# A change to a kernel

A Trainium2 kernel in raw Bass. Each change is traced through the code before it is run; then its result is given, and at the end why.

## The inputs

From the reference program:

~~~python
kernel_name = 'mk_vit_tower_cls_d1_tok_img256_r4_f965d7'
~~~

The reference program's inputs, by name, type and shape:

~~~text
x: float32 [32, 64, 64, 3]
cls_tok: float32 [1, 1, 64]
L0_tok_fc0_w: float32 [3, 32]
L0_tok_fc0_b: float32 [32]
L0_tok_sw0: float32 [32, 32, 20, 20]
L0_tok_cw0: float32 [32, 32]
L0_tok_cb0: float32 [32]
L0_tok_sw1: float32 [32, 32, 20, 20]
L0_tok_cw1: float32 [32, 32]
L0_tok_cb1: float32 [32]
L0_tok_sw2: float32 [32, 32, 20, 20]
L0_tok_cw2: float32 [32, 32]
L0_tok_cb2: float32 [32]
L0_tok_sw3: float32 [32, 32, 20, 20]
L0_tok_cw3: float32 [32, 32]
L0_tok_cb3: float32 [32]
L0_tok_fc1_w: float32 [32, 64]
L0_tok_fc1_b: float32 [64]
L0_tok_fc2_w: float32 [64, 1]
L0_tok_fc2_b: float32 [1]
L0_attn_w_qkv: float32 [64, 192]
L0_attn_b_qkv: float32 [192]
L0_attn_w_proj: float32 [64, 64]
L0_attn_b_proj: float32 [64]
L0_ffn_gate_w: float32 [64, 64]
L0_ffn_lattice_weights: float32 [64, 64, 64]
L0_ffn_out_w: float32 [64, 64]
L0_ffn_out_b: float32 [64]
L0_ffn_ln_g: float32 [64]
L0_ffn_ln_b: float32 [64]
~~~

## The kernel

This version passes the check below. Parts that the changes do not touch are left out, as marked.

~~~python
# ... lines 1 to 3 stand in the diff
NIMG, GRID, CH, MODES, LAYERS = 32, 64, 32, 20, 4
FC = 64
RI = 2
B4 = 4
NG = 4
GIMG = B4 * NG
PASSES = NIMG // GIMG
PIX = GRID * GRID
BANK = 512
KYG = MODES // B4
KXD = MODES // B4
MIXB = KYG * KXD
KOUT = RI * MODES
Q = 32
OCT = 8
NOCT = GIMG // OCT
ROUNDS = GIMG // 2
SPW = KYG * KOUT
N_MIX = (MIXB + 3) // 4
SETS = 2
RING = 5
SLOT = [0, 1, 2, 3, 4]
LAST = MODES - B4
FB = 4
EXPAND_AT = 4
BIAS = CH
DH0 = CH + 1
EH0 = DH0 + KOUT
TABLE = EH0 + 4 * Q
TOK = GRID + 1
HEADS, HD = 8, 8
EXPERTS, TOPK = 64, 6
RADIUS = 32
EH = EXPERTS // 2
EPS = 1e-5
NT = NIMG * TOK
# ... lines 40 to 44 left out
VH = HD + 1
LW = EXPERTS + 2
SENTINEL = -3.0e38
LB = 8
# ... lines 49 to 71 left out
class Count:
    def __init__(self, sem, per_turn, unit=1, credit=0):
        self.sem, self.stride, self.unit, self.credit = sem, per_turn * unit, unit, credit
class Steps:
    def __init__(self, eng):
        self.eng, self.turn = eng, 0
    def wait(self, count, done):
        value = self.turn * count.stride + done * count.unit + count.credit
        if value > 0:
            self.eng.wait_ge(count.sem, value)
    def next(self):
        self.turn += 1
def vit_kernel(nc, coords_w, coords_c, expand0, fc0_t, tables, spec_w, fc1_w, fc1_b, fc2_w, fc2_b,
# ... lines 85 to 87 left out
    ctx = ExitStack()
    with ctx:
        def sb(name, shape, dt=F32):
            return ctx.enter_context(nc.sbuf_tensor(name, shape, dt))
# ... lines 92 to 98 stand in the diff
        MIXED = sb("MIXED", [128, MIXB * 128])
        S0 = sb("S0", [128, NOCT * SPW])
        work, spec_mem = WORK[:], SPEC[:].rearrange("p a b c -> p (a b c)")
        pieces = [SW[:, i] for i in range(RING)]
        XP = work[:, 0:4096].rearrange("p (s h u c v) -> p s h u c v", s=4, h=2, c=CH, v=2)
        Z = [work[:, at:at + 1024].rearrange("p (y c v) -> p y c v", c=CH, v=2) for at in (8192, 9216, 6144, 7168)]
        COORDS = work[:, 8192:10240].rearrange("p (s h u c v) -> p s h u c v", s=NOCT, h=2, c=CH, v=2)
        ZC = work[:, 0:2048].rearrange("p (s y c v) -> p s y c v", s=NOCT, c=CH, v=2)
        G = work[:, 0:8192].rearrange("p (s b h o v) -> p s b h o v", s=2, b=B4, o=CH, v=2)
        MODE = [m.rearrange("p (y k o) -> p y k o", y=2, o=2 * CH)
                for m in (work[:, 8192:8192 + 2 * MODES * CH], spec_mem[:, 0:2 * MODES * CH])]
        FH = work[:, 4096:8192].rearrange("p (r n) -> p r n", n=BANK)
        HO = work[:, 8192:10240].rearrange("p (a b) -> p a b", a=4)
        DW = sb("DW", [128, 2, 2 * Q])
        EW = sb("EW", [128, 3 * GRID])
        ident = sb("ident", [128, 128])
        TABLES = sb("TABLES", [128, LAYERS, TABLE])
        E0 = sb("E0", [128, OCT, 128])
        F0 = sb("F0", [CH, OCT, Q])
        W0 = sb("W0", [128, OCT, CH])
        W1 = sb("W1", [128, FC])
        B1 = sb("B1", [128, 1])
        W2 = sb("W2", [128, CH])
        B2 = sb("B2", [128, 1])
        WQKVZ, WP = sb("WQKV", [128, 3 * GRID]), sb("WP", [GRID, GRID])
        WQKV = WQKVZ[0:GRID]
        BQK, BV, BP = sb("BQK", [GRID, 2]), sb("BV", [TOK, GRID]), sb("BP", [TOK, GRID])
        GATE, WO, OB = sb("GATE", [GRID, EXPERTS]), sb("WO", [128, GRID]), sb("OB", [TOK, GRID])
        LNG, LNB = sb("LNG", [TOK, GRID]), sb("LNB", [TOK, GRID])
        HM = sb("HM", [GRID, HEADS])
        OUTSIDE = sb("OUTSIDE", [TOK, TOK])
        BAND4 = sb("BAND4", [TOK, 4 * TOK])
        T1 = work[:, 0:5120].rearrange("p (s a b) -> p s a b", s=2, a=KOUT)
        TR = work[:, 5120:10240].rearrange("p (r a b c) -> p r a b c", r=2, a=B4, b=MODES)
        PSALL = ctx.enter_context(nc.psum_tensor("PSALL", [128, 8, BANK], F32))
        PS = [PSALL[:, i, :] for i in range(8)]
        w_bank, spec_bank, mix_bank = PS[0:4], PS[4:6], PS[6:8]
        first_consts, consts = sem("columns_dft_loaded"), sem("consts_loaded")
        psum_zeroed, ring_zeroed = sem("psum_zeroed"), sem("weights_ring_zeroed")
        NF = GIMG * FB // 2
        xp_ready, c_full = Count(sem("pixels_on_partitions"), GIMG), Count(sem("columns_full"), ROUNDS)
        z_ready = Count(sem("rows_on_partitions"), GIMG)
        sp_full, sp_ready = Count(sem("sp_full"), ROUNDS), Count(sem("sp_ready"), ROUNDS)
        mix_full, mix_ready = Count(sem("mix_full"), N_MIX), Count(sem("mix_ready"), N_MIX)
        piece_used = Count(sem("weights_piece_used"), KYG, credit=KYG - 1)
        piece_in = [Count(sem(f"weights_piece_loaded{i}"), SLOT.count(i), unit=64) for i in range(RING)]
# ... lines 145 to 152 stand in the diff
        xw_in, xc_in = Count(sem("coords_pixels_loaded"), 1, unit=16), Count(sem("coords_loaded"), 1, unit=16)
        fc1_full, fc1_ready = Count(sem("fc1_full"), NF), Count(sem("fc1_ready"), NF)
        fc2_full, fc2_ready = Count(sem("fc2_full"), GIMG), Count(sem("fc2_ready"), GIMG)
        ho_out = Count(sem("hidden_stored"), NG, unit=128)
        arena = X[:].rearrange("p g b q c w -> p (g b q c w)")
# ... lines 158 to 164 left out
        V = T1[0:TOK, 0].rearrange("p a b -> p (a b)")[:, 0:NIMG * HEADS * VH].rearrange("p (b h e) -> p b h e", b=NIMG, h=HEADS)
# ... lines 166 to 169 left out
        KMZ = sw_mem[:, 8320:8320 + 2 * HEADS * CT].rearrange("p (r h t) -> p r h t", r=2, h=HEADS)
        KM = KMZ[0:GRID]
        HT = HEADS * TOK
        PR = sw_mem[0:TOK, 0:4 * HT].rearrange("p (r h t) -> p r h t", r=4, h=HEADS)
        PTZ = sw_mem[:, 4 * HT:6 * HT].rearrange("p (r h t) -> p r h t", r=2, h=HEADS)
# ... lines 175 to 179 left out
        SC = XC[0:TOK].rearrange("p b c w -> p (b c w)").rearrange("p (b e) -> p b e", b=NIMG)
# ... lines 181 to 184 left out
        LT = modes_mem[:, 0:NT]
        PARTS3 = sw_mem[:, 0:NT].bitcast(BF16).rearrange("p (g t) -> p g t", g=2)
        REST = sw_mem[:, 6 * HT + 1024:6 * HT + 1024 + 2 * NT].rearrange("p (g t) -> p g t", g=2)
        WE = spec_mem[:, 0:EXPERTS // 2 * GRID].rearrange("p (e d) -> p e d", d=GRID)
        SEL = sw_mem[:, 6 * HT:6 * HT + 1024].bitcast(BF16).rearrange("p (e n) -> p e n", n=128)
        SQ = T1[0:TOK].rearrange("p s a b -> p (s a b)")[:, 0:NIMG * GRID].rearrange("p (b d) -> p b d", b=NIMG)
        M8 = spec_mem[0:TOK, 2560:2560 + NIMG * 8].rearrange("p (b e) -> p b e", b=NIMG)
        smx = sb("smx", [TOK, NIMG, HEADS])
        emx = sb("emx", [TOK, NIMG, HEADS])
        rden = sb("rden", [TOK, NIMG, HEADS])
        st = sb("st", [TOK, 4, NIMG])
        h_in, last_h_in, tail_w = sem("tokens_loaded"), sem("last_tokens_loaded"), sem("tail_weights_loaded")
        middle_h_in, wide_zeroed = sem("middle_tokens_loaded"), sem("qkv_rows_zeroed")
        hidden_tokens = hid_scr.rearrange("p g b (h w) -> h (p g b) w", w=GRID)
        keys_zeroed, probs_zeroed = sem("lower_keys_zeroed"), sem("lower_probabilities_zeroed")
        we_in, sel_ready, zeros_set = sem("expert_weights_loaded"), sem("selector_ready"), sem("part_zeros_set")
        nv_full, nv_ready, em_ready, nw_ready = sem("outside_full"), sem("outside_ready"), sem("exp_max_ready"), sem("outside_weighed")
# ... lines 202 to 230 left out
        def straight(eng, d, x):
            at = 64 * x + RI * B4 * d
# ... lines 233 to 235 left out
        def tail_sync(sp):
            sp.dma_start(H[1:TOK, NIMG - B4:], hidden_tokens[:, NIMG - B4:]).then_inc(last_h_in, 16)
# ... lines 238 to 246 left out
        def tail_tensor(pe):
# ... lines 248 to 287 left out
            def scores(b):
# ... lines 289 to 295 left out
                if b % BC == 0:
                    pe.wait_ge(km_ready, HEADS * (b // BC + 1))
# ... lines 298 to 315 left out
            def values(b):
# ... lines 317 to 319 left out
                for h in range(HEADS):
                    at, v = (b % BC * HEADS + h) * VH, (b * HEADS + h) * VH
# ... lines 322 to 434 left out
        def tail_scalar(act):
            act.wait_ge(tail_w, 16 * TAIL_LOADS)
            def feature_rows(c, rows, done):
                act.wait_ge(yt_full, done + c + 1)
                nc.scalar.copy(YT[0:rows, c * CT:(c + 1) * CT], PS[c % 2][0:rows, 0:CT]).then_inc(yt_ready, 1)
# ... lines 440 to 475 left out
            def gate_logits_out(c):
                act.wait_ge(lg_full, c + 1)
                if c == 0:
                    act.wait_ge(km_ready, HEADS * NC)
                nc.scalar.copy(LG[:, c * BC:(c + 1) * BC, 0:EXPERTS],
                               (PS[7] if c < 2 else PS[1])[0:TOK, 0:BC * EXPERTS].rearrange("p (b e) -> p b e", b=BC)).then_inc(lg_ready, 1)
            def high_part(c):
                t = slice(c * CT, (c + 1) * CT)
                act.wait_ge(st_full, c + 1)
                nc.scalar.copy(PARTS3[0:3 * EH, :, t], PSALL[0:3 * EH, 6:8, 0:CT]).then_inc(high_ready, 1)
# ... lines 486 to 489 left out
            for i in range(TAIL_STEPS):
# ... lines 491 to 495 left out
                if 1 <= i <= NIMG:
# ... lines 497 to 499 left out
                    if b % BC == BC - 1:
                        a = slice(b - BC + 1, b + 1)
                        nc.scalar.activation(emx[:, a], smx[:, a], ACT.Exp, scale=-1.0).then_inc(em_ready, 1)
# ... lines 503 to 543 left out
        def tail_pool(pool):
            pool.wait_ge(tail_w, 16 * TAIL_LOADS)
            def square(n, k):
                a = slice(k * LB, (k + 1) * LB)
                pool.wait_ge(centred, n * LK + k + 1)
                nc.gpsimd.tensor_tensor(Y[:, a, 1, :] if n < 2 else SQ[:, a], TMP[:, a], TMP[:, a], ALU.mult).then_inc(squared, 1)
            pool.wait_ge(mix_full.sem, PASSES * LAYERS * mix_full.stride)
# ... lines 551 to 562 left out
            def weigh_outside(c):
                a = slice(c * BC, (c + 1) * BC)
                pool.wait_ge(em_ready, c + 1)
                nc.gpsimd.tensor_tensor(NV[:, a].rearrange("p b (h e) -> p (b h) e", h=HEADS),
                                        NV[:, a].rearrange("p b (h e) -> p (b h) e", h=HEADS),
                                        emx[:, a].rearrange("p b h -> p (b h)").unsqueeze(2).broadcast_to([TOK, BC * HEADS, HD]),
                                        ALU.mult).then_inc(nw_ready, 1)
# ... lines 570 to 628 left out
        def tail_vector(dve):
# ... lines 630 to 636 left out
            def rows(x, n):
# ... lines 638 to 643 left out
            def variances(squares, n, k):
# ... lines 645 to 647 left out
                nc.vector.tensor_scalar(st[:, 1, a], st[:, 1, a], 1.0 / GRID, EPS, ALU.mult, ALU.add).then_inc(var_ready, 1)
# ... lines 649 to 653 left out
            def first_norm(k):
                a = deviations(0, k)
                nc.vector.tensor_tensor(Y[:, a, 0, :], TMP[:, a], over(st[:, 3, a]), ALU.mult).then_inc(y_ready, 1)
            def in_head(m):
                if m in (9, 10):
                    if m == 9:
                        dve.wait_ge(fc1_full.sem, fc1_full.stride + GIMG)
# ... lines 661 to 667 left out
            def tail():
# ... lines 669 to 673 left out
                for c in range(NC):
# ... lines 675 to 682 left out
                    nc.vector.tensor_tensor(V[:, c * BC:(c + 1) * BC, :, 0:HD],
                                            heads(PS[4][0:TOK, 0:BC * GRID].rearrange("p (b d) -> p b d", b=BC)),
                                            heads(rows(BV[:], BC)), ALU.add).then_inc(v_ready, 1)
                def attended(c):
# ... lines 687 to 694 left out
                    nc.vector.tensor_tensor(heads(O[:, a, :]), heads(O[:, a, :]),
                                            inverse.unsqueeze(2).broadcast_to([TOK, BC * HEADS, HD]), ALU.mult).then_inc(o_ready, 1)
# ... lines 697 to 702 left out
                def choice(k, step):
# ... lines 704 to 709 left out
                    if step == 1:
                        link(nc.vector.tensor_tensor(SC[:, a], LG[:, a, 0:EXPERTS],
                                                     M8[:, a, 0:1].broadcast_to([TOK, LB, EXPERTS]), ALU.subtract))
                        dve.sem_inc(le_ready, 1)
# ... lines 714 to 724 left out
                    if step in (7, 8):
# ... lines 726 to 728 left out
                        nc.vector.tensor_tensor(SC3[k % 2][:, :, g], SC[:, a, g * EH:(g + 1) * EH].unsqueeze(2).broadcast_to(thrice),
                                                st[:, 3, a].unsqueeze(2).unsqueeze(3).broadcast_to(thrice), ALU.mult).then_inc(sc_ready, 1)
# ... lines 731 to 735 left out
                for i in range(TAIL_STEPS):
                    if i < NIMG:
# ... lines 738 to 740 left out
                        nc.vector.tensor_tensor(
                            PR[:, i % 4].rearrange("p (a h) t -> p a (h t)", a=2), SPR[i % 2][0:TOK],
                            BAND4[:].unsqueeze(1).broadcast_to([TOK, 2, 4 * TOK]), ALU.mult).then_inc(s_ready, 1)
                        dve.wait_ge(s_ready, i + 1)
                        nc.vector.reduce_max(smx[:, i, :], PR[:, i % 4], AX.X).then_inc(max_ready, 1)
# ... lines 746 to 749 left out
                    if i >= LN_STEP:
                        k, step = (i - LN_STEP) // LB, (i - LN_STEP) % LB
                        a, past = slice(k * LB, (k + 1) * LB), slice((k - 1) * LB, k * LB)
                        if k < LK and step == 0:
                            dve.wait_ge(pj_ready, (k + 1) * LB // BC)
                            nc.vector.reduce_sum(st[:, 0, a], H[:, a], AX.X).then_inc(sum_ready, 1)
                        if k < LK and step == 1:
                            dve.wait_ge(sum_ready, k + 1)
                            nc.vector.tensor_scalar(st[:, 0, a], st[:, 0, a], 1.0 / GRID, None, ALU.mult).then_inc(mean_ready, 1)
# ... lines 759 to 761 left out
                        if k < LK and step == 5:
                            dve.wait_ge(squared, LK + k + 1)
                            nc.vector.reduce_sum(st[:, 1, a], Y[:, a, 1, :], AX.X).then_inc(square_sum_ready, 1)
                        if k < LK and step == 6:
                            dve.wait_ge(square_sum_ready, k + 1)
                            nc.vector.tensor_scalar(st[:, 1, a], st[:, 1, a], 1.0 / GRID, EPS, ALU.mult, ALU.add).then_inc(var_ready, 1)
# ... lines 768 to 770 left out
                        if 0 < k <= LK and step in (1, 2):
                            at = slice((k - 1) * LB + (step - 1) * BC, (k - 1) * LB + step * BC)
# ... lines 773 to 776 left out
                    if i == CHOICE_AT - 1:
                        dve.wait_ge(ho_out.sem, PASSES * ho_out.stride)
# ... lines 779 to 793 left out
                def finish_last(k):
                    variances(SQ, 2, k)
                    a = deviations(2, k)
                    nc.vector.tensor_tensor(TMP[:, a], TMP[:, a], over(st[:, 3, a]), ALU.mult).then_inc(ln_ready, 1)
# ... lines 798 to 828 left out
        def _(sp):
            def load_coords(p):
                sp.dma_start(COORDS.rearrange("p s h u c v -> p (s h u c v)"), coords_w[p]).then_inc(xw_in.sem, 16)
                sp.dma_start(XC[:].rearrange("p b c w -> p (b c w)"), coords_c[p]).then_inc(xc_in.sem, 16)
# ... lines 833 to 839 left out
            turn, passes = Steps(sp), Steps(sp)
            def load_piece(kxd, layer):
# ... lines 842 to 846 left out
                for j in range(B4):
# ... lines 848 to 851 left out
            def load_modes(n, count):
                for x in range(2):
                    sp.dma_start(MODE[n % 2][64 * x:64 * x + KOUT].rearrange("p y k o -> p y (k o)"),
                                 spec_scr[n].rearrange("d (s y x) m -> (d s) x y m", y=2, x=2)[:, x]).then_inc(count.sem, 16)
            def layer(p, l):
# ... lines 857 to 862 left out
                turn.wait(mix_ready, N_MIX)
                for n in range(1, NG):
                    sp.dma_start(spec_scr[n].rearrange("x j m -> j x m"),
                                 MIXED[n:128:NG].rearrange("j (x m) -> j x m", x=KXD)).then_inc(stored[n].sem, 16)
# ... lines 867 to 873 stand in the diff
                    load_piece(kxd, l)
            load_pieces(0)
            for p in range(PASSES):
# ... lines 877 to 883 stand in the diff
                        load_pieces((l + 1) % LAYERS)
                for n in range(NG):
                    if p == PASSES - 1 and n == 1:
                        sp.wait_ge(ho_out.sem, ho_out.stride)
                        sp.dma_start(H[0:1], cls_rows).then_inc(h_in, 16)
                        sp.dma_start(H[1:TOK, 0:GIMG], hidden_tokens[:, 0:GIMG]).then_inc(h_in, 16)
                    if p == PASSES - 1 and n == NG - 1:
                        sp.wait_ge(ho_out.sem, ho_out.stride + 128 * n)
                        sp.dma_start(H[1:TOK, GIMG:NIMG - B4], hidden_tokens[:, GIMG:NIMG - B4]).then_inc(middle_h_in, 16)
                    passes.wait(fc2_ready, B4 * (n + 1))
                    for d in range(4):
                        for q in range(2):
                            sp.dma_start(
                                hid_scr[p, n].rearrange("b (j q d n) -> q d j b n", j=2, q=2, d=4)[q, d],
                                HO[Q * d:Q * d + 2, :, 256 * q:256 * q + 256]).then_inc(ho_out.sem, 16)
                passes.next()
            sp.wait_ge(ho_out.sem, PASSES * NG * 128)
            tail_sync(sp)
# ... lines 902 to 908 stand in the diff
            turn, cols, passes, firsts = Steps(pe), Steps(pe), Steps(pe), Steps(pe)
            def dft_columns(banks, pixels):
                for i in range(2):
                    for h in range(2):
                        for j in range(2):
                            for p in range(4):
                                m = pe.matmul(banks[p][64 * j:64 * j + 64, 256 * i:256 * i + 256], DW[Q * p:Q * p + Q, h, :],
                                              pixels[Q * p:Q * p + Q, i, h, 4 * j:4 * j + 4].rearrange("p u c v -> p c u v"),
                                              start=(h == 0), stop=(h == 1), skip_group_check=True, tile_position=(Q * p, 64 * j))
                return m
            def columns(r):
                cols.wait(xp_ready, 2 * r + 2)
                if r == 1:
                    turn.wait(x_ready, 0)
                elif r:
                    cols.wait(z_ready, 2 * r)
                s = 2 * r % 4
                dft_columns(w_bank if r else PS[4:8], XP[:, s:s + 2]).then_inc(c_full.sem, 1)
            def dft_rows(l, bank, at, z):
                for kyg in range(KYG):
                    m = pe.matmul(bank[:, at + kyg * KOUT:at + kyg * KOUT + 128],
                                  z[:, 2 * kyg:2 * kyg + 2].rearrange("p y c v -> p (y c v)"), TABLES[:, l, DH0:DH0 + 128],
                                  start=True, stop=True)
                return m
            def rows(l, k):
                r = k // 2
                cols.wait(z_ready, max(k + 1, 2))
                if k % 2 == 0:
                    if r < 2:
                        turn.wait(g_ready, 0)
# ... lines 939 to 949 left out
            def first_columns_dft():
                firsts.wait(xw_in, 1)
                dft_columns(PS[4:8], COORDS).then_inc(c0_full.sem, 1)
# ... lines 953 to 963 left out
            def first_expand(r):
                if r == 0:
                    firsts.wait(s0_ready, 1)
                    firsts.wait(w0_ready, 1)
                if r >= 2:
                    turn.wait(sp_ready, r - 1)
                for i in range(2 * r, 2 * r + 2):
                    m = pe.matmul(PS[2 + r % 2][:, i % 2 * SPW:(i % 2 + 1) * SPW], E0[:, i % OCT, :],
                                  S0[:, i // OCT * SPW:(i // OCT + 1) * SPW], start=True, stop=True)
# ... lines 973 to 975 left out
            def mix():
                for blk in range(MIXB):
# ... lines 978 to 980 left out
                    if kyg == 0:
                        turn.wait(piece_in[SLOT[kxd]], SLOT[:kxd + 1].count(SLOT[kxd]))
                    if blk % 4 == 0 and job >= 2:
                        turn.wait(mix_ready, job - 1)
                    for q in range(B4):
                        c = (4 * kyg + q) * CH
                        m = pe.matmul(mix_bank[job % 2][32 * q:32 * q + RI * GIMG, (blk % 4) * 128:(blk % 4 + 1) * 128],
                                      SPEC[:, kyg, 4 * kxd + q, :], pieces[SLOT[kxd]][:, :, c:c + CH],
                                      start=True, stop=True, tile_position=(0, 32 * q))
                    if kyg == KYG - 1:
                        m.then_inc(piece_used.sem, 1)
                    if blk % 4 == 3 or blk == MIXB - 1:
                        if kyg == KYG - 1:
                            m = pe.matmul(mix_bank[job % 2][32 * q:32 * q + RI * GIMG, (blk % 4) * 128:(blk % 4 + 1) * 128],
# ... lines 995 to 1087 stand in the diff
                first_rows(s)
            for r in range(ROUNDS):
                first_expand(r)
            for p in range(PASSES):
                layer(p, 0)
                turn.next()
                for l in range(1, LAYERS):
                    layer(p, l)
# ... lines 1096 to 1101 stand in the diff
                            k = 2 * m0 + d // 2
                            if d == 0 and m0 == 0 and p + 1 < PASSES:
                                firsts.wait(z0_ready, NOCT)
                            if d % 2 == 0 and k >= 2:
                                passes.wait(fc1_ready, k - 1)
                            for j in range(2):
                                m = pe.matmul(PS[4 + d][FC * j:FC * (j + 1), :], W1[Q * d:Q * d + Q, :],
                                              X[Q * d:Q * d + Q, m0 // B4, m0 % B4, 2 * j:2 * j + 2].rearrange("p q c w -> p (q c w)"),
                                              start=True, stop=True, tile_position=(Q * d, FC * j))
                            if d % 2:
                                m.then_inc(fc1_full.sem, 1)
                    if m0:
                        if m0 >= 3:
                            passes.wait(fc2_ready, m0 - 2)
                        passes.wait(fc1_ready, 2 * m0)
                        for i in range(FB):
                            m = pe.matmul(PS[(m0 - 1) % 2][32 * i:32 * i + 32, :], W2[:], FH[:, (m0 - 1) % 2 * FB + i, :],
                                          start=True, stop=True, tile_position=(0, 32 * i))
                        m.then_inc(fc2_full.sem, 1)
                    if p + 1 < PASSES:
# ... lines 1122 to 1125 left out
                        if EXPAND_AT <= m0 < EXPAND_AT + ROUNDS:
                            first_expand(m0 - EXPAND_AT)
                passes.wait(fc2_ready, GIMG)
                passes.next()
# ... lines 1130 to 1136 stand in the diff
                nc.scalar.copy(
                    SPEC[:].rearrange("p k m (r y x n) -> p n x y (k m) r", r=RI, x=2, n=NG)[:, r // 2, r % 2],
                    banks[r % 2][:, 0:2 * SPW].rearrange("p (b n r) -> p b n r", b=2, r=RI)
                ).then_inc(sp_ready.sem, 1)
            def mixed(p, l):
                for j in range(N_MIX):
                    turn.wait(mix_full, j + 1)
                    w = min(BANK, MIXB * 128 - j * BANK)
                    nc.scalar.copy(MIXED[:, j * BANK:j * BANK + w].rearrange("p (n o v) -> p n v o", o=CH, v=2),
                                   mix_bank[j % 2][:, 0:w].rearrange("p (n v o) -> p n v o", o=CH, v=2)).then_inc(mix_ready.sem, 1)
                turn.wait(mix_ready, N_MIX)
                if l == 0 and p:
# ... lines 1149 to 1159 stand in the diff
                nc.scalar.copy(S0[:], PS[2][:, 0:NOCT * SPW]).then_inc(s0_ready.sem, 1)
                firsts.next()
            def layer(p, l):
                if l:
# ... lines 1164 to 1173 stand in the diff
            for p in range(PASSES):
                for l in range(LAYERS):
                    layer(p, l)
                    turn.next()
                for m in range(GIMG):
                    for e in range(2):
                        k = 2 * m + e
                        passes.wait(fc1_full, k + 1)
                        if m >= 2 and e == 0:
                            passes.wait(fc2_full, m - 1)
                        s = k % 4 * 2
                        nc.scalar.activation(FH[:, s:s + 2, :], PSALL[:, 4 + 2 * e:6 + 2 * e, :], ACT.Gelu, bias=B1[:, 0:1]
                                             ).then_inc(fc1_ready.sem, 1)
                    if p + 1 < PASSES:
# ... lines 1188 to 1191 left out
                passes.next()
            tail_scalar(act)
        @block.vector
        def _(dve):
# ... lines 1196 to 1209 stand in the diff
                                    X[:, n, b].rearrange("p q c (h w) -> p h (q c) w", h=2)).then_inc(xp_ready.sem, 1)
            def rows_onto_partitions(z, bank, b):
                return nc.vector.transpose(
                    z.rearrange("p y c v -> p c y v"),
                    PSALL[:, bank:bank + 4, 256 * b:256 * b + 256].rearrange("p k (c g) -> p c k g", c=CH))
            def first_rows_onto_partitions():
                firsts.wait(c0_full, 1)
                for s in range(NOCT):
                    rows_onto_partitions(ZC[:, s], 4, s).then_inc(z0_ready.sem, 1)
            def first_weights():
# ... lines 1220 to 1237 stand in the diff
                        if r >= 2:
                            turn.wait(sp_full, r - 1)
                        for i in range(2):
                            rows_onto_partitions(Z[(2 * r + i) % 4], 0 if r else 4, i).then_inc(z_ready.sem, 1)
# ... lines 1242 to 1251 stand in the diff
            for p in range(PASSES):
                layer(0)
                turn.next()
                for l in range(1, LAYERS):
# ... lines 1256 to 1258 left out
                if p + 1 < PASSES:
                    first_rows_onto_partitions()
                for m in range(GIMG):
                    if m % 4 == 0 and m:
                        passes.wait(ho_out, m // 4)
                    if m == 1 and p + 1 < PASSES:
                        first_weights()
                    if p == PASSES - 1:
                        in_head(m)
                    passes.wait(fc2_full, m + 1)
                    nc.vector.tensor_scalar(HO[:, m % 4, :], PS[m % 2], B2[:, 0:1], None, ALU.add
                                            ).then_inc(fc2_ready.sem, 1)
                if p + 1 < PASSES:
                    passes.wait(ho_out, NG)
                passes.next()
            tail()
        @block.gpsimd
        def _(pool):
# ... lines 1277 to 1287 left out
def constants():
# ... lines 1289 to 1306 left out
    rows = np.zeros((LAYERS, 128, KOUT + 4 * Q), f)
    for l in range(LAYERS):
        forward = [row_of(l, p, 2 * half + q, c) for half in range(2) for p in range(4) for q in range(2) for c in range(4)]
        forward = np.array(forward).reshape(2, Q)
        inverse = [row_of(l, 2 * half + p, q, 2 * t + c)
                   for half in range(2) for p in range(2) for t in range(SETS) for q in range(4) for c in range(2)]
        inverse = np.array(inverse).reshape(2, Q)
        rows[l, :, 0:KOUT] = dft_h[:, forward].transpose(1, 0, 2, 3, 4).reshape(128, KOUT)
        back = idft_h[:, :, inverse].transpose(0, 1, 2, 4, 3).reshape(KOUT, 4 * Q)
        rows[l, 0:KOUT, KOUT:], rows[l, 64:64 + KOUT, KOUT:] = back, back
    band = (np.abs(np.subtract.outer(np.arange(TOK), np.arange(TOK))) <= RADIUS).astype(f)
    return {
        "dft_w": dft_w.reshape(128, 2, 2 * Q).astype(f), "rows": rows,
        "head_mask": np.kron(np.eye(HEADS, dtype=f), np.ones((HD, 1), f)),
        "outside": 1 - band, "band4": np.tile(band * f(HD ** -0.5), (1, 4)),
        "idft_w": np.pad(idft_w.reshape(128, GRID), ((0, 0), (GRID, GRID))).astype(f), "ident": np.eye(128, dtype=f),
    }
def layout(inputs):
    import numpy as np
    a = {k: np.asarray(v) for k, v in inputs.items()}
    tok = {k[len("L0_tok_"):]: v for k, v in a.items() if k.startswith("L0_tok_")}
    d = constants()
# ... lines 1329 to 1338 stand in the diff
    for i in range(OCT):
        f0[:, i, i] = fc0.T
        for y in range(4):
            e0[y, i, :, i, y] = fc0
    d["fc0_t"] = f0.reshape(CH, OCT, Q)
    e0 = e0.reshape(2, 2, OCT, 4, OCT, 2, 2, CH).transpose(0, 2, 3, 1, 4, 5, 7, 6)
    d["expand0"] = e0.reshape(128, OCT, 128)
    table = np.zeros((128, LAYERS, TABLE), np.float32)
    for l in range(LAYERS):
        table[:, l, 0:CH], table[:, l, BIAS] = np.tile(tok[f"cw{l}"].T, (4, 1)), np.tile(tok[f"cb{l}"], 4)
        table[:, l, DH0:] = rows[l]
    d["tables"] = table
    sw = np.stack([tok[f"sw{i}"] for i in range(LAYERS)])
    sw = sw.reshape(LAYERS, CH, CH, KXD, B4, KYG, B4)
    d["spec_w"] = sw.transpose(0, 3, 6, 1, 5, 4, 2).reshape(LAYERS, KXD, B4, CH, MODES * CH)
    d["fc1_w"] = np.tile(tok["fc1_w"], (B4, 1))
    d["fc1_b"] = np.tile(tok["fc1_b"], 2)[:, None]
    w2 = np.zeros((128, CH), np.float32)
    w2[0:FC, 0], w2[FC:128, 1] = tok["fc2_w"][:, 0], tok["fc2_w"][:, 0]
    d["fc2_w"] = w2
    d["fc2_b"] = np.repeat(tok["fc2_b"], 128)[:, None]
# ... lines 1360 to 1362 left out
    d["b_qk"] = att["b_qkv"][0:2 * GRID].reshape(2, GRID).T
    every = lambda v: np.tile(v, (TOK, 1))
    d["b_v"], d["b_proj"] = every(att["b_qkv"][2 * GRID:]), every(att["b_proj"])
    d["gate_w"], d["out_w"] = ffn["gate_w"].T, np.tile(ffn["out_w"].T, (2, 1))
    d["w_expert"] = ffn["lattice_weights"].reshape(EXPERTS // 2, 128, GRID).transpose(1, 0, 2)
    d["out_b"], d["ln_g"], d["ln_b"] = every(ffn["out_b"]), every(ffn["ln_g"]), every(ffn["ln_b"])
    d["cls_rows"] = np.tile(a["cls_tok"].reshape(1, 1, GRID), (1, NIMG, 1))
    return {k: np.ascontiguousarray(v) for k, v in d.items()}
INS = ["coords_w", "coords_c", "expand0", "fc0_t", "tables", "spec_w", "fc1_w", "fc1_b", "fc2_w", "fc2_b",
       "w_qkv", "b_qk", "b_v", "w_proj", "b_proj", "gate_w", "w_expert", "out_w", "out_b", "ln_g", "ln_b", "cls_rows",
       "head_mask", "outside", "band4", "dft_w", "idft_w", "ident"]
# ... lines 1374 to 1387 left out
~~~

## The check

Each version is built for the chip and then run in the instruction-level simulator with its race detector on. The run must end, and the outputs must be finite and agree with the reference within bounds. A version can fail by a data race, a semaphore race, a deadlock, NaN or inf, wrong values, a read of memory that it has not written, or a refusal by the build. The simulator fills memory that was never written with NaN and refuses most reads of bytes that still belong to an earlier tile. The race detector takes semaphore waits and drains, with what follows from them, as order. Queue order serves between TensorE's matmuls and transposes, except in the row-tile case below; on another engine it does not order a compute instruction's write after an earlier compute instruction's read, whatever the distance. It also counts as data races, when nothing orders them, two engines on one PSUM bank and 32-partition quadrant, reads included; two matmuls from different row tiles of one tiling mode into one bank and quadrant; and two Pool instructions in which different Q7 cores both read or both write the same 16 partitions, the cores being counted from each operand's start partition. A wait on an engine's compute instruction covers its earlier compute instructions. Most reads of SBUF or PSUM bytes last written under another tensor's name are refused, padding included.

## Change 1, to the kernel above

~~~diff
--- before.py
+++ after.py
@@ -1,3 +1,4 @@
+import itertools
 from contextlib import ExitStack
 import concourse.bass as bass
 from concourse import mybir
@@ -92,7 +93,7 @@
         def sem(name):
             return ctx.enter_context(nc.semaphore(name))
         X = sb("X", [128, NG, B4, 4, 4, GRID])
-        XC = sb("XC", [128, GIMG, 2, GRID])
+        XC = sb("XC", [128, OCT, 4, GRID])
         WORK = sb("WORK", [128, 2 * 5120])
         SPEC = sb("SPEC", [128, KYG, MODES, RI * GIMG])
         SW = sb("SW", [128, RING, B4, MODES * CH])
@@ -145,8 +146,9 @@
         stored = [Count(sem(f"modes_stored{g}"), 1, unit=16) for g in range(NG)]
         straight_in = Count(sem("first_modes_copied"), 1, unit=16 * 2 * KXD)
         loaded = [None] + [Count(sem(f"modes_loaded{g}"), 1, unit=32) for g in range(1, NG)]
-        ih_full, g_ready = Count(sem("inverse_rows_full"), 2 * NG), Count(sem("inverse_rows_ready"), 4 * NG, credit=4)
-        x_full, x_ready = Count(sem("x_full"), 4 * NG, credit=16), Count(sem("x_ready"), 4 * NG, credit=16)
+        ih_full, g_ready = Count(sem("inverse_rows_full"), GIMG), Count(sem("inverse_rows_ready"), GIMG)
+        ic_full, t_ready = Count(sem("inverse_columns_full"), 2 * GIMG), Count(sem("inverse_columns_turned"), 2 * GIMG)
+        x_full, x_ready = Count(sem("x_full"), GIMG), Count(sem("x_ready"), GIMG)
         c0_full, z0_ready = Count(sem("coords_columns_full"), 1), Count(sem("coords_rows_on_partitions"), NOCT)
         s0_full, s0_ready = Count(sem("coords_spectrum_full"), 1), Count(sem("coords_spectrum_ready"), 1)
         w0_full, w0_ready = Count(sem("fc0_pointwise_full"), 1), Count(sem("fc0_pointwise_ready"), 1)
@@ -867,7 +869,7 @@
                 for n in range(1, NG):
                     turn.wait(stored[n], 1)
                     if n >= 2:
-                        turn.wait(ih_full, 2 * (n - 1))
+                        turn.wait(ih_full, 4 * (n - 1))
                     load_modes(n, loaded[n])
             def load_pieces(l):
                 for kxd in range(RING):
@@ -877,7 +879,7 @@
                 for l in range(LAYERS):
                     layer(p, l)
                     if l == LAYERS - 1 and p + 1 < PASSES:
-                        turn.wait(ih_full, 6)
+                        turn.wait(ih_full, 12)
                         load_coords(p + 1)
                     turn.next()
                     if l + 1 < LAYERS or p + 1 < PASSES:
@@ -902,7 +904,6 @@
         @block.tensor
         def _(pe):
             pe.sem_inc(piece_used.sem, piece_used.credit)
-            pe.sem_inc(x_full.sem, x_full.credit)
             pe.wait_ge(psum_zeroed, 1)
             pe.wait_ge(first_consts, 32)
             pe.wait_ge(consts, 16 * CONST_LOADS)
@@ -995,93 +996,89 @@
                                           SPEC[:, kyg, 4 * kxd + q, :], pieces[SLOT[kxd]][:, :, c:c + CH],
                                           start=True, stop=True, tile_position=(0, 32 * q))
                         m.then_inc(mix_full.sem, 1)
-            def inverse_rows(l, n, y):
-                if n == 0 and y == 0:
+            def place(i):
+                y, x = i // 2 % 2, i % 2
+                return i // B4, y, x, 2 * x + y
+            def arm():
+                for bank in range(4):
+                    pe.matmul(PS[bank], ident[:], work[:, 0:BANK], start=True, stop=True)
+            def inverse_rows(l, i):
+                n, y, x, b = place(i)
+                if i == 0:
                     turn.wait(mix_ready, N_MIX)
                     turn.wait(straight_in, 1)
-                elif y == 0:
+                elif i % B4 == 0:
                     turn.wait(loaded[n], 1)
-                if n or y:
-                    turn.wait(g_ready, 4 * n + 2 * y)
-                for a, b in ((0, 8), (8, MODES // 2)):
+                if i:
+                    turn.wait(g_ready, i)
+                for a, b, bank, at in ((0, 8, 4, 0), (8, MODES // 2, 5, 0)):
                     for z in range(2):
-                        for x in range(2):
-                            m = pe.matmul(PSALL[64 * z:64 * z + 64, 4 + 2 * x + a // 8, 0:(b - a) * 2 * CH],
-                                          TABLES[64 * x:64 * x + 64, l, EH0 + 64 * z:EH0 + 64 * z + 64],
-                                          MODE[n % 2][64 * x:64 * x + 64, y, a:b, :],
-                                          start=True, stop=True, tile_position=(64 * x, 64 * z))
+                        m = pe.matmul(PSALL[64 * z:64 * z + 64, bank, at:at + (b - a) * 2 * CH],
+                                      TABLES[64 * x:64 * x + 64, l, EH0 + 64 * z:EH0 + 64 * z + 64],
+                                      MODE[n % 2][64 * x:64 * x + 64, y, a:b, :],
+                                      start=True, stop=True, tile_position=(64 * x, 64 * z))
                 m.then_inc(ih_full.sem, 1)
-            def pointwise(l, n, t):
-                for half in range(2):
-                    if n or t:
-                        turn.wait(x_ready, 2 * (2 * n + t) - 1 + half)
-                    elif l == 0:
-                        passes.wait(xc_in, 1)
-                    for z in range(2):
-                        p, bank = 2 * z + half, PS[2 * half + z]
-                        row = slice(Q * p, Q * p + Q)
-                        for q in range(4):
-                            col = slice(Q * q, Q * q + Q)
-                            if l == 0:
-                                pe.matmul(bank[col, :], W0[row, SETS * q + t, :],
-                                          XC[row, n * B4:(n + 1) * B4].rearrange("p b c w -> p (b c w)"),
-                                          start=True, stop=True, skip_group_check=True, tile_position=(Q * p, Q * q))
-                            else:
-                                pe.matmul(bank[col, :], TABLES[row, l, 0:CH],
-                                          X[row, n, :, q, 2 * t:2 * t + 2, :].rearrange("p b c w -> p b (c w)"),
-                                          start=True, stop=True, skip_group_check=True, tile_position=(Q * p, Q * q))
-            def image_columns(n, t, p, b):
-                for c in range(2):
-                    h = 4 * (2 * p + t)
-                    for z in range(2):
-                        m = pe.matmul(PS[2 * p + z][:, 2 * b * GRID:(2 * b + 2) * GRID],
-                                      G[64 * z:64 * z + 64, n % 2, b, h:h + 4, :, c].rearrange("p q o -> p (q o)"),
-                                      EW[64 * z:64 * z + 64, (1 - c) * GRID:(3 - c) * GRID],
-                                      start=False, stop=True, skip_group_check=True, tile_position=(64 * z, 0))
-                return m
-            def first_columns(l):
-                for y in range(2):
-                    for x in range(2):
-                        turn.wait(g_ready, 2 * y + x + 1)
-                        for p in range(2):
-                            m = image_columns(0, 0, p, 2 * x + y)
-                            if y and x:
-                                m.then_inc(x_full.sem, 1)
-                        if y == 0 and x == 0:
-                            inverse_rows(l, 0, 1)
-            def inverse_columns(n, t):
-                for p in range(2):
-                    for y in range(2):
-                        for x in range(2):
-                            if t == 0 and p == 0:
-                                turn.wait(g_ready, 4 * n + 2 * y + x + 1)
-                            m = image_columns(n, t, p, 2 * x + y)
-                    m.then_inc(x_full.sem, 1)
-            def keep_busy(count):
-                for i in range(count):
-                    pe.matmul(spec_bank[0][:, :], ident[:], work[:, 0:BANK], start=True, stop=True)
+            def image_columns(i, z):
+                n, y, x, b = place(i)
+                for w in range(2):
+                    for q in range(4):
+                        m = pe.matmul(PS[6 + z][Q * q:Q * q + Q, 256 * w:256 * w + 256],
+                                      EW[64 * z:64 * z + 64, GRID + Q * w:GRID + Q * w + Q],
+                                      G[64 * z:64 * z + 64, n % 2, b].rearrange("p (m q) o v -> p q m v o", q=4)[:, q],
+                                      start=True, stop=True, skip_group_check=True, tile_position=(64 * z, Q * q))
+                        if w and q == 3:
+                            m.then_inc(ic_full.sem, 1)
+                        yield
+            def image_pointwise(l, i, z):
+                n, y, x, b = place(i)
+                for q in range(4):
+                    for p in (2 * z, 2 * z + 1):
+                        row, image = slice(Q * p, Q * p + Q), n * B4 + b
+                        m = pe.matmul(PS[2 * (i % 2) + z][Q * q:Q * q + Q, 256 * (p % 2):256 * (p % 2) + 256],
+                                      TABLES[row, l, 0:CH] if l else W0[row, 4 * (image // OCT) + q, :],
+                                      X[row, n, b, q].rearrange("p c w -> p (c w)") if l else
+                                      XC[row, image % OCT].rearrange("p c w -> p (c w)"),
+                                      start=False, stop=True, skip_group_check=True, tile_position=(Q * p, Q * q))
+                        if z and q == 3 and p == 3:
+                            m.then_inc(x_full.sem, 1)
+                        yield
+            def issue(*parts):
+                for _ in itertools.zip_longest(*parts):
+                    pass
             def layer(p, l):
                 if l:
                     forward(l)
                     cols.next()
                 mix()
-                pointwise(l, 0, 0)
-                keep_busy(3)
-                inverse_rows(l, 0, 0)
-                for n in range(NG):
-                    for t in range(SETS):
-                        if n == NG - 1 and t and l < LAYERS - 1:
-                            columns(0)
-                        if n == NG - 1 and t and l == LAYERS - 1 and p + 1 < PASSES:
-                            first_columns_dft()
-                        if n or t:
-                            pointwise(l, n, t)
-                        if n or t:
-                            inverse_columns(n, t)
-                        else:
-                            first_columns(l)
-                        if n + 1 < NG:
-                            inverse_rows(l, n + 1, t)
+                arm()
+                inverse_rows(l, 0)
+                inverse_rows(l, 1)
+                issue(image_columns(0, 0), image_columns(0, 1))
+                if l == 0:
+                    passes.wait(xc_in, 1)
+                for i in range(GIMG):
+                    if i + 2 < GIMG:
+                        inverse_rows(l, i + 2)
+                    elif i + 1 < GIMG:
+                        turn.wait(g_ready, GIMG)
+                    turn.wait(t_ready, 2 * i + 1)
+                    if i + 1 == GIMG:
+                        issue(image_pointwise(l, i, 0))
+                        turn.wait(t_ready, 2 * i + 2)
+                        issue(image_pointwise(l, i, 1))
+                    elif i % 2:
+                        issue(image_columns(i + 1, 0))
+                        turn.wait(t_ready, 2 * i + 2)
+                        issue(image_columns(i + 1, 1), image_pointwise(l, i, 0))
+                        issue(image_pointwise(l, i, 1))
+                    else:
+                        turn.wait(t_ready, 2 * i + 2)
+                        issue(image_columns(i + 1, 0), image_columns(i + 1, 1))
+                        issue(image_pointwise(l, i, 0), image_pointwise(l, i, 1))
+                if l < LAYERS - 1:
+                    columns(0)
+                elif p + 1 < PASSES:
+                    first_columns_dft()
             first_columns_dft()
             first_pointwise()
             for s in range(NOCT):
@@ -1096,6 +1093,7 @@
                     turn.next()
                 turn.wait(x_ready, 0)
                 turn.wait(g_ready, 0)
+                turn.wait(t_ready, 0)
                 for m0 in range(GIMG + 1):
                     if m0 < GIMG:
                         for d in range(4):
@@ -1130,7 +1128,6 @@
             tail_tensor(pe)
         @block.scalar
         def _(act):
-            act.sem_inc(x_ready.sem, x_ready.credit)
             turn, passes, firsts = Steps(act), Steps(act), Steps(act)
             def spectrum(r, banks):
                 turn.wait(sp_full, r + 1)
@@ -1149,11 +1146,11 @@
                     act.wait_ge(ho_out.sem, p * ho_out.stride)
                 for x in range(2):
                     straight(act, KXD - 1, x)
-            def activated(l, n, t, p):
-                turn.wait(x_full, 4 * n + 2 * t + p + 1)
+            def activated(l, i):
+                turn.wait(x_full, i + 1)
                 nc.scalar.activation(
-                    X[:, n].rearrange("p b (z d) c w -> p d z b (c w)", z=2)[:, p, :, :, 2 * t * GRID:2 * (t + 1) * GRID],
-                    PSALL[:, 2 * p:2 * p + 2, :].rearrange("p z (b n) -> p z b n", b=B4),
+                    X[:, i // B4, 2 * (i % 2) + i // 2 % 2].rearrange("p q c w -> p (q c w)"),
+                    PSALL[:, 2 * (i % 2):2 * (i % 2) + 2, :].rearrange("p z n -> p (z n)"),
                     ACT.Gelu, bias=TABLES[:, l, BIAS:BIAS + 1]).then_inc(x_ready.sem, 1)
             def first_spectrum():
                 firsts.wait(s0_full, 1)
@@ -1164,10 +1161,8 @@
                     for r in range(ROUNDS):
                         spectrum(r, spec_bank)
                 mixed(p, l)
-                for n in range(NG):
-                    for t in range(SETS):
-                        for d in range(2):
-                            activated(l, n, t, d)
+                for i in range(GIMG):
+                    activated(l, i)
             first_spectrum()
             for r in range(ROUNDS):
                 spectrum(r, PS[2:4])
@@ -1196,14 +1191,14 @@
             for i in range(8):
                 z = nc.vector.memset(PS[i], 0.0)
             z.then_inc(psum_zeroed, 1)
-            dve.sem_inc(g_ready.sem, g_ready.credit)
             dve.wait_ge(first_consts, 32)
             turn, cols, passes, firsts = Steps(dve), Steps(dve), Steps(dve), Steps(dve)
             def pixels_onto_partitions(k):
                 n, b = k // B4, k % B4
-                if k == 0:
-                    turn.wait(x_full, 12 - 4 * NG)
-                turn.wait(x_ready, 4 * (n + 1) - 4 * NG)
+                if k < 2:
+                    turn.wait(x_ready, B4)
+                else:
+                    turn.wait(x_ready, 4 * (n + 1) - 4 * NG)
                 if k >= 4:
                     cols.wait(c_full, (k - 4) // 2 + 1)
                 nc.vector.transpose(XP[:, k % 4].rearrange("p h u c v -> p (h u) v c"),
@@ -1220,18 +1215,22 @@
                 firsts.wait(w0_full, 1)
                 nc.vector.tensor_copy(W0[:].rearrange("p a b -> p (a b)"), PS[3][:, 0:OCT * CH]).then_inc(w0_ready.sem, 1)
                 firsts.next()
-            def inverse_rows_out(n, y, x):
-                if x == 0:
-                    turn.wait(ih_full, 2 * n + y + 1)
-                    if n >= 2 and y == 0:
-                        turn.wait(x_full, 4 * (n - 1))
-                nc.vector.transpose(G[:, n % 2, 2 * x + y].rearrange("p h o v -> p o h v"),
-                                    PSALL[:, 4 + 2 * x:6 + 2 * x, :].rearrange("p k (h o v) -> p (k h) o v", o=CH, v=2)
+            def inverse_rows_out(i):
+                turn.wait(ih_full, i + 1)
+                nc.vector.transpose(G[:, i // B4 % 2, 2 * (i % 2) + i // 2 % 2].rearrange("p h o v -> p o h v"),
+                                    PSALL[:, 4:6, :].rearrange("p k (h o v) -> p (k h) o v", o=CH, v=2)
                                     .rearrange("p h o v -> p o h v")
                                     ).then_inc(g_ready.sem, 1)
+            def inverse_columns_out(i, z):
+                turn.wait(ic_full, 2 * i + z + 1)
+                if i >= 2:
+                    turn.wait(x_ready, i - 1)
+                nc.vector.transpose(PSALL[:, 2 * (i % 2) + z, :].rearrange("p (m h w) -> p h m w", h=2, w=Q),
+                                    PSALL[:, 6 + z, :].rearrange("p (h m o) -> p h m o", h=2, o=CH)
+                                    ).then_inc(t_ready.sem, 1)
             def layer(l):
                 if l:
-                    for k in range(4):
+                    for k in range(2, 4):
                         pixels_onto_partitions(k)
                     for r in range(ROUNDS):
                         cols.wait(c_full, r + 1)
@@ -1242,10 +1241,14 @@
                         if 2 * r + 4 < GIMG:
                             pixels_onto_partitions(2 * r + 4)
                             pixels_onto_partitions(2 * r + 5)
-                for n in range(NG):
-                    for y in range(2):
-                        for x in range(2):
-                            inverse_rows_out(n, y, x)
+                inverse_rows_out(0)
+                for i in range(GIMG):
+                    if i + 1 < GIMG:
+                        inverse_rows_out(i + 1)
+                    for z in range(2):
+                        inverse_columns_out(i, z)
+                    if l + 1 < LAYERS and i in (13, 14):
+                        pixels_onto_partitions(i - 13)
             in_head, tail = tail_vector(dve)
             first_rows_onto_partitions()
             first_weights()
@@ -1329,10 +1332,10 @@
     rows = d.pop("rows")
     xa = np.ones((NIMG, 4, 4, 4, 4, GRID), np.float32)
     xa[:, 0:3] = a["x"].reshape(NIMG, 4, 4, 4, GRID, 3).transpose(0, 5, 1, 2, 3, 4)
-    xc = xa.reshape(PASSES, GIMG, 4, 4, 4, SETS, 2, GRID)
+    xc = xa.reshape(PASSES, 2, OCT, 4, 4, 4, 4, GRID)
     xa = xa.reshape(PASSES, NOCT, OCT, 4, 4, 4, 2, 2, 2, Q)
     d["coords_w"] = xa.transpose(0, 5, 9, 1, 8, 4, 6, 2, 3, 7).reshape(PASSES, 128, NOCT * 1024)
-    d["coords_c"] = xc.transpose(0, 4, 3, 5, 2, 1, 6, 7).reshape(PASSES, 128, GIMG * 128)
+    d["coords_c"] = xc.transpose(0, 5, 1, 4, 3, 2, 6, 7).reshape(PASSES, 128, GIMG * 128)
     fc0 = np.concatenate([tok["fc0_w"], tok["fc0_b"][None]], 0)
     f0 = np.zeros((CH, OCT, OCT, 4), np.float32)
     e0 = np.zeros((4, OCT, 4, OCT, 4, CH), np.float32)
~~~

### Trace

1. The hunks, in order.
- `itertools` is imported.
- `XC` becomes [128, 8, 4, 64], which is 2048 words, as before.
- `ih_full`, `g_ready`, `x_full` and `x_ready` get per-image strides and lose their credits. `ic_full` and `t_ready` are new, 32 per turn.
- SP thresholds become `4 * (n - 1)` and 12.
- The `x_full` credit increment goes.
- The inverse transform is rewritten per image: `arm` (banks 0-3), `inverse_rows` (banks 4, 5), `image_columns` (banks 6, 7), `image_pointwise` (banks 0-3, `start=False`).
- A `t_ready` wait is added before the head.
- ACT: the credit goes; `activated` runs per image, over two banks.
- DVE: the credit goes; `inverse_columns_out` is added, PSUM to PSUM; the pixel transposes for k = 0, 1 move earlier.
- `coords_c` gets a new layout.

2. `XC` and `coords_c`. `xc` is (PASSES, 2, OCT, ch, a, b, c, w). The transpose (0,5,1,4,3,2,6,7) gives partitions b, two, a, ch = 4·2·4·4 = 128 and free OCT·4·64 = 2048. Within a quadrant the row is 16·two + 4·a + ch. `f0[:, i, i]` puts weights on rows 4i to 4i+3, and the code picks `W0[row, 4 * (image // OCT) + q, :]`, so i = 4·two + a with a = q. `XC[row, image % OCT]` supplies 256 columns. `SC` still sees 2048/32 = 64 per image. The layout agrees.

3. Column path values. G row index is 2h + v, with h = 4m + q and m = 2p + t. The operand `"p (m q) o v -> p q m v o"` at q gives 4·2·32 = 256 columns, and `EW[..., GRID + Q*w : +Q]` gives 32 output rows, at partitions 32q. The DVE transpose turns each 32×32 block: partition becomes 32q + o, column m·64 + h·32 + w with m = (p, t, c). Thus row-half p lands at 256·p and c4 at 64·(2t+c), which is where `image_pointwise` adds, `256 * (p % 2)`. `activated` reads z·512 + (p%2)·256, which is index p of X's q dimension. The values are consistent.

4. Does accumulating onto DVE-written data work? The Trainium skill's PSUM page says VectorE writes leave the written bits alone, and a matmul without `first_mm` adds where the bit is set. `arm` writes all 128 partitions × 512 columns of banks 0-3 with `start=True`. From there to the end of the image loop nothing with `start=True` goes to banks 0-3: `inverse_rows` uses 4 and 5, `image_columns` 6 and 7. The bits stay set. `work[:, 0:BANK]` holds ZC or XP data already ordered by z0_ready or xp_ready, and DVE rewrites it only after `ih_full`, a later PE increment.

5. Semaphores, first trips. PE: rows(0) raises ih to 1; DVE transposes, g = 1; rows(1) waits g 1; image_columns(0) raises ic to 2. At i = 0, rows(2) waits g 2, which DVE gives after `inverse_rows_out(1)`; then t 1 and t 2 come from `inverse_columns_out(0, z)`. Pointwise(0) raises x_full to 1 and ACT raises x_ready. At i = 2 DVE waits x_ready 1 before overwriting bank pair 0. At i = 13 rows(15) waits g 15, supplied by `inverse_rows_out(14)` in DVE's trip 13. At i = 14 PE waits g 16, supplied in DVE's trip 14; at i = 15 it waits t 31, then 32. No cycle appears.

6. Reuse of buffers. `load_modes(n)` for n = 2 waits ih 4: images 0 to 3 used `MODE[0]`. n = 3 waits 8. Coordinates go over `MODE[0]` after ih 12, when group 2 is done. The XP slots 0 and 1 written at DVE's i = 13, 14 lie in G half 0, last read by image 11; ic_full 27 or more has been waited on. X images 0 and 1 are in group 0, covered by x_ready 4. These close.

7. Row tiles. The check does not take TensorE queue order across row tiles of one tiling mode into one bank and quadrant. `inverse_rows` now sends x = 0 and x = 1 (row tiles 0 and 64) to the same banks 4 and 5. Between image 0 and image 1 stands `turn.wait(g_ready, i)`, whose increment DVE gives after waiting on `ih_full`. That orders every pair. `image_columns` keeps row tile 64z in bank 6 + z, so no two row tiles meet there.

8. Same question for `image_pointwise`. Its lines are `for q in range(4): for p in (2 * z, 2 * z + 1):` with output `PS[2 * (i % 2) + z][Q * q:Q * q + Q, 256 * (p % 2):...]` and `tile_position=(Q * p, Q * q)`. Image 0, z = 0, q = 0:
- p = 0: bank 0, partitions 0-31, columns 0-255, row tile 0.
- p = 1: bank 0, partitions 0-31, columns 256-511, row tile 32.

Both are 32×32-tiled matmuls. The removed `pointwise` used `PS[2 * half + z]` with p = 2z + half, so each row tile had its own bank. Now p = 0 and 1 share bank 0, and p = 2 and 3 share bank 1.

9. Could anything order the pair? The generator only yields between matmuls; `issue` puts at most a z = 1 matmul into bank 1 between them. No wait stands inside `issue`, and neither matmul's completion is waited on before the other. Disjoint columns do not help: the skill's PSUM page records that two TensorE writes from different row tiles of one mode into one bank × quadrant collide, with an error at four or more fp32 columns. These have 256. A middle trip, i = 7, z = 1, q = 2 is alike: p = 2 and 3 both target bank 3, partitions 64-95, row tiles 64 and 96. The last image, issued one z at a time, puts them back to back.

10. New DVE operands: `inverse_columns_out` has one PSUM input and a 4-byte PSUM output, which VectorE may use. It reads bank 6 + z after `ic_full` and writes bank 2(i%2) + z after x_ready i − 1. While it writes pair i%2, PE's pointwise for the previous image is in the other pair. For z = 1 at odd i, pointwise of z = 0 waits for t 2i + 2. No other-engine conflict appears.

11. Weighing: data layout, bits, counts and buffer reuse hold on the printed lines. The pair in step 8 is unordered on every schedule, from the first image of the first layer. The forecast is a data race reported as a PSUM bank conflict between row tiles.

Verdict before the run: it fails with a data race (chance of passing: 6 in 100).

### Result

The version failed with a data race.

~~~text
PsumBankConflict: PSUM bank conflict (core 0): PE WRITE(PSALL) and the earlier PE WRITE(PSALL) both use PSUM bank 0, partitions 0-31, and nothing orders them: the earlier instruction is PE instruction #241 and engine PE is only synchronized with PE instructions through #220. PSUM collision: two Tensor Engine matmuls from different row tiles (stationary operands at SBUF partitions 0 and 32, tiling mode 32x32) write the same PSUM bank quadrant (partitions 0-31 and 0-31) without ordering. The PE array runs different row tiles of one tiling mode concurrently; on trn2 this is NRT error 1004 (PSUM_COLLISION) at 4 or more fp32 columns per matmul and silently wrong sums at 1-2 columns.
Prior Instruction I-848 :  PE Matmult out=[dt.float32@PSALL_set:[[4096, 32], [1, 256]]] in=[dt.float32@XC_set:[[2048, 32], [1, 256]], dt.float32@W0_set:[[256, 32], [1, 32]]] start_tensor_calc=False stop_tensor_calc=True tile_size=(32, 32) tile_position=(0, 0) 
Current Instruction I-850 :  PE Matmult out=[dt.float32@PSALL_set+256:[[4096, 32], [1, 256]]] in=[dt.float32@XC_set+65536:[[2048, 32], [1, 256]], dt.float32@W0_set+8192:[[256, 32], [1, 32]]] start_tensor_calc=False stop_tensor_calc=True tile_size=(32, 32) tile_position=(32, 0) 
~~~

## Trying a fix

Steps 8 and 9 found this. I-848 is p = 0, tile position (0, 0); I-850 is p = 1, position (32, 0), at column offset 256 of bank 0. Both belong to `image_pointwise` for image 0, q = 0. The pair needs a completion wait in between.

~~~diff
--- before.py
+++ after.py
@@ -150,4 +150,5 @@
         ic_full, t_ready = Count(sem("inverse_columns_full"), 2 * GIMG), Count(sem("inverse_columns_turned"), 2 * GIMG)
         x_full, x_ready = Count(sem("x_full"), GIMG), Count(sem("x_ready"), GIMG)
+        half_full = [Count(sem(f"pointwise_half_full{z}"), GIMG) for z in range(2)]
         c0_full, z0_ready = Count(sem("coords_columns_full"), 1), Count(sem("coords_rows_on_partitions"), NOCT)
         s0_full, s0_ready = Count(sem("coords_spectrum_full"), 1), Count(sem("coords_spectrum_ready"), 1)
@@ -1032,6 +1033,8 @@
             def image_pointwise(l, i, z):
                 n, y, x, b = place(i)
-                for q in range(4):
-                    for p in (2 * z, 2 * z + 1):
+                for p in (2 * z, 2 * z + 1):
+                    if p % 2:
+                        turn.wait(half_full[z], i + 1)
+                    for q in range(4):
                         row, image = slice(Q * p, Q * p + Q), n * B4 + b
                         m = pe.matmul(PS[2 * (i % 2) + z][Q * q:Q * q + Q, 256 * (p % 2):256 * (p % 2) + 256],
@@ -1040,4 +1043,6 @@
                                       XC[row, image % OCT].rearrange("p c w -> p (c w)"),
                                       start=False, stop=True, skip_group_check=True, tile_position=(Q * p, Q * q))
+                        if q == 3 and p % 2 == 0:
+                            m.then_inc(half_full[z].sem, 1)
                         if z and q == 3 and p == 3:
                             m.then_inc(x_full.sem, 1)
~~~

Each z finishes its even row tile in all four quadrants before the odd one starts, so every shared bank and quadrant is ordered. Each count rises once per image and z, GIMG per turn, and its wait follows its increment on TensorE, so no cycle forms. The last matmul still raises `x_full`. Separate semaphores per z leave no uncounted increment. The remaining risk is a second fault further on, in the tail or the left-out lines. Chance of passing: 80 in 100.

The patched version passed the check.

The run confirms that a completion wait between the even and the odd row tile clears the collision and lets the build and the simulated run finish with agreeing outputs; it was not run on a chip. The patch cures the fault. It gives up the overlap of the two row tiles within each `z`, and the wait also holds back whatever TensorE work `issue` queues behind it. Two separate semaphores, rather than one, were not tested as a necessity.

## Why change 1 failed

The deciding rule is in the check's text and on the Trainium skill's PSUM page: TensorE queue order does not serve across row tiles of one mode that write one bank and quadrant, and disjoint columns do not help. The old `pointwise` was protected by `PS[2 * half + z]`, which gave each row tile its own bank. A chip would be harmed: the page gives error 1004 at four or more columns, and here there are 256.

The trace in hindsight. The forecast was right, by the right cause. Step 8 decided it, and step 9 ruled out an ordering wait. Two details are false, and neither bears on the verdict. Step 1 has `ih_full` lose a credit, which it never had. Step 10's wait for t 2i + 2 does not hold at i = 15, where the z = 0 pointwise is issued after t 31; it writes bank 2 while DVE reads bank 7 and writes bank 3, so no conflict follows. The patched version leaves alone the armed banks, the `start=False` accumulation, the existing counts and the buffer reuse that steps 4 to 7 and 10 closed, so its pass supports those closings in the simulator; on a chip they are not run.

To carry over. When row-tiled matmuls are regrouped so that their outputs share a PSUM bank, list row tile, bank and quadrant for every matmul, and compare all pairs, not only neighbours. Two different row tiles of one tiling mode in one bank and quadrant need an order that rests on the earlier one's completion, even at disjoint columns.
